# A change to a kernel

A Trainium2 kernel in raw Bass for eight cores. Each change is traced through the code before it is run; then its result is given, and at the end why.

## The inputs

The reference program's inputs, by name, type and shape, before any split over the cores:

~~~text
L0_attn_x: float32 [4, 4096, 1024]
L0_attn_Wd: float32 [1024, 1024]
L0_attn_bd: float32 [1024]
L0_attn_Wi: float32 [1024, 1024]
L0_attn_bi: float32 [1024]
L0_attn_gamma: float32 [1024]
L0_attn_beta: float32 [1024]
L0_ffn_router_w: float32 [1024, 8]
L0_ffn_w1: float32 [8, 1024, 4096]
L0_ffn_b1: float32 [8, 4096]
L0_ffn_w2: float32 [8, 4096, 1024]
L0_ffn_b2: float32 [8, 1024]
L0_ffn_gamma: float32 [8, 1024]
L0_ffn_beta: float32 [8, 1024]
~~~

## The kernel

This version passes the check below. Parts that the changes do not touch are left out, as marked.

~~~python
import numpy as np
from contextlib import ExitStack
import concourse.bass as bass
import concourse.mybir as mybir
from concourse.bass import IndirectOffsetOnAxis
from concourse.bass_utils import run_bass_kernel_spmd
F32 = mybir.dt.float32
BF16 = mybir.dt.bfloat16
I32 = mybir.dt.int32
U32 = mybir.dt.uint32
AF = mybir.ActivationFunctionType
ALU = mybir.AluOpType
AX = mybir.AxisListType
D = 1024
FC = 8
FF = 4096
E = 8
T_ALL = 4096
T_OWN = 2048
ST = 512
NT = T_ALL // ST
OWN0 = NT // 2
NU = T_ALL // 128
NV = T_OWN // 128
U0 = NU - NV
BLK = 128
NB = (2 * T_OWN + E * (BLK - 1)) // BLK
NCH = 4
CH = 8192
NCA = 3
NXR = 6
NID = 8
XB = 6
IDW = 16
BIG = 1 << 20
SEED = float(0x5F3759DF - 0x400000 - 0x80000000)
EPS1 = 1e-5
EPS2 = 1e-6
MAXB = T_OWN // BLK
C_IOTA, C_THR = 0, 8
C_JJ = C_THR + MAXB - 1
C_JV = C_JJ + NB
C_DP = C_JV + NB
C_WC = C_DP + 1
C_TOK = C_WC + NCH
C_P = C_TOK + NV
C_N = C_P + 1
def constants():
    p = np.arange(128, dtype=np.float32)[:, None]
    c = np.zeros((128, C_N), dtype=np.float32)
    c[:, C_IOTA:C_THR] = np.arange(E)
    c[:, C_THR:C_JJ] = BLK * np.arange(1, MAXB)
    c[:, C_JJ:C_JV] = np.arange(NB)
    c[:, C_JV:C_DP] = BLK * np.arange(NB)
    c[:, C_DP:C_WC] = p + T_OWN
    c[:, C_WC:C_TOK] = p + 128 * np.arange(NCH)
    c[:, C_TOK:C_P] = p + 128 * np.arange(NV)
    c[:, C_P:] = p
    return c
def build_nc():
    nc = bass.Bass("TRN2", target_bir_lowering=False)
    def din(name, shape):
        return nc.dram_tensor(name, shape, F32, kind="ExternalInput").ap()
# ... lines 64 to 70 left out
    rw = din("rw", [128, FC * E])
    w1t = din("w1t", [E * NCH * 128, CH])
    w2t = din("w2t", [E * NCH * 128, CH])
    b1t = din("b1t", [128, 32 * E])
    rowt = din("rowt", [E, 3 * D])
    out = nc.dram_tensor("out", [T_OWN + BLK, D], F32, kind="ExternalOutput").ap()
    xn2d = nc.dram_tensor("xn2_scr", [T_OWN + 128, D], BF16, kind="Internal").ap()
    ids = nc.dram_tensor("ids_scr", [E * T_OWN, IDW], F32, kind="Internal").ap()
# ... lines 79 to 83 left out
    def sem(name):
        return stack.enter_context(nc.semaphore(name))
    def sems(name, n):
        return [sem(f"{name}{i}") for i in range(n)]
    def sb(name, shape, dt, scope=stack):
        return scope.enter_context(nc.sbuf_tensor(name, shape, dt))
# ... lines 90 to 93 left out
    idl, xgl, b1l, rowl, yadd = sems("idl", NID), sems("xgl", NXR), sem("b1l"), sem("rowl"), sem("yadd")
    w1l, w2l = sems("w1l", NCH), sems("w2l", NCH)
    xtt, dimm, stt_, rtt, rtr, rnk, cntm = (
        sem("xtt"), sem("dimm"), sem("stt_"), sem("rtt"), sem("rtr"), sem("rnk"), sem("cntm"))
    tT, w1m, w2m = sem("tT"), sem("w1m"), sem("w2m")
    xnd, xte, diev, xxd, xn2, rte, gsg, gel = (
        sem("xnd"), sem("xte"), sem("diev"), sem("xxd"), sem("xn2"), sem("rte"), sem("gsg"), sem("gel"))
# ... lines 101 to 104 left out
    xTe, psv, yv, b1s = sem("xTe"), sem("psv"), sem("yv"), sem("b1s")
    bta = sems("bta", 2)
    zer, p_seq, rsd, st2, idc = sem("zer"), sem("p_seq"), sem("rsd"), sem("st2"), sem("idc")
# ... lines 108 to 118 left out
    mv_s = [sb(f"mv_s{i}", [128, 2], F32) for i in range(2)]
    mv_m = [sb(f"mv_m{i}", [128, 2], F32) for i in range(2)]
    rss = [sb(f"rss{i}", [128, 1], F32) for i in range(2)]
# ... lines 122 to 149 left out
    idxf = sb("idxf", [128, NB], F32)
    idxx = sb("idxx", [128, NB], I32)
    idxrow = sb("idxrow", [128, NB], I32)
    chg = sb("chg", [128, NB], F32)
    wbase = sb("wbase", [128, NB], F32)
    idxw = sb("idxw", [128, NB * NCH], I32)
    idsb = sb("idsb", [128, NB * 2], F32)
    idxt = sb("idxt", [128, NB], I32)
    idxo = sb("idxo", [128, NB], I32)
    bst2 = sb("bst2", [128, 12], F32)
    mv2 = sb("mv2", [128, 2], F32)
    rs2 = sb("rs2", [128, 1], F32)
    v_h = sb("v_h", [128, 1], F32)
    v_t = sb("v_t", [128, 1], F32)
    w1a = sb("w1a", [128, NCA * CH], BF16)
    pall = stack.enter_context(nc.psum_tensor("pall", [128, 4096], F32))
    def bank(i, n=1):
        return pall[:, i * 512:(i + n) * 512]
    ssm = ExitStack()
    wdi_b = sb("wdi_b", [128, 2 * FC * D], BF16, ssm)
# ... lines 170 to 182 left out
    ones_b = sb("ones_b", [128, 128], BF16, ssm)
    rs1 = sb("rs1", [128, NU], F32, ssm)
    nm1 = sb("nm1", [128, NU], F32, ssm)
    rp1 = sb("rp1", [128, NV], F32, ssm)
    st2c = sb("st2c", [128, 2 * NV], F32, ssm)
    tg = sb("tg", [128, NV * 2 * IDW], F32, ssm)
    bd_c = sb("bd_c", [128, FC], F32, ssm)
    bi_c = sb("bi_c", [128, FC], F32, ssm)
    ssm.close()
    ffn = ExitStack()
    w1b = sb("w1b", [128, (NCH - NCA) * CH], BF16, ffn)
    w2sb = sb("w2sb", [128, NCH * CH], BF16, ffn)
    hT = [sb(f"hT_{i}", [128, 32 * BLK], BF16, ffn) for i in range(2)]
    oh = sb("oh", [128, NB * E], F32, ffn)
    b1a = sb("b1a", [128, 32 * E], F32, ffn)
    b1x = sb("b1x", [128, 32 * E], F32, ffn)
    xrow = [sb(f"xrow_{i}", [128, D], BF16, ffn) for i in range(NXR)]
    xT = [sb(f"xT_{i}", [128, FC * BLK], BF16, ffn) for i in range(2)]
    b1c = [sb(f"b1c_{i}", [128, 32], F32, ffn) for i in range(2)]
    tb = [sb(f"tb_{i}", [128, D], F32, ffn) for i in range(2)]
    rowc = sb("rowc", [128, 3 * D], F32, ffn)
    def tokens_psum(v):
        return bank(4 + 2 * (v % 2), 2).rearrange("p (b f) -> p b f", f=512)
    def w1_chunk(c):
        return w1a[:, c * CH:(c + 1) * CH] if c < NCA else w1b[:, (c - NCA) * CH:(c - NCA + 1) * CH]
    def id_of(j):
        return idsb[:, 2 * j:2 * j + 2]
    def up_psum(i):
        return pall[:, (i % 3) * 512:(i % 3) * 512 + BLK]
    with nc.Block() as block:
        @block.sync
        def _(y):
            def load_x(u):
                if u >= XB:
                    y.wait_ge(xnd, u - XB + 1)
                y.dma_start(x1[u % XB][:], ssm_x[u * 128:(u + 1) * 128, :]).then_inc(xl[u % XB], 16)
            def load_xp(v):
                if v >= 4:
                    y.wait_ge(xo[v % 4], 16 * (v // 4))
                    y.wait_ge(xn2, v - 3)
                u = U0 + v
                y.dma_start(xp[v % 4][:], ssm_x[u * 128:(u + 1) * 128, :]).then_inc(xp_ld[v % 4], 16)
            def store_mid(v):
                y.wait_ge(ymid, v + 1)
                y.dma_start(out[v * 128:(v + 1) * 128, :], xp[v % 4][:]).then_inc(xo[v % 4], 16)
            def store_xn2(v):
                y.wait_ge(xn2, v + 1)
                y.dma_start(xn2d[v * 128:(v + 1) * 128, :], xr[v % 3][:]).then_inc(xns[v % 3], 16)
            for u in range(6):
                load_x(u)
            y.wait_ge(zer, 1)
            y.dma_start(ids.rearrange("(p b a) w -> p b (a w)", p=128, b=4),
                        w1a[:, 0:1024].bitcast(F32).unsqueeze(1).to_broadcast([128, 4, 512])
                        ).then_inc(idz, 16)
            y.dma_start(xn2d[T_OWN:T_OWN + 128, :], w1a[:, 0:1024]).then_inc(idz, 16)
            for u in range(6, 10):
                load_x(u)
            for t in range(NU + 7):
                if t == 4:
                    y.wait_ge(gbl, 32)
                    y.dma_start(out[T_OWN:T_OWN + BLK, :], bet_r[:]).then_inc(dmp, 16)
                if t + 10 < NU:
                    load_x(t + 10)
                if 0 <= t - 22 < NV:
                    store_mid(t - 22)
                if 0 <= t - 19 < NV:
                    load_xp(t - 19)
                if 0 <= t - 23 < NV:
                    store_xn2(t - 23)
            y.wait_ge(stt_, NV)
            y.dma_start(b1a[:], b1t).then_inc(b1l, 16)
        @block.gpsimd
        def _(q):
            chain = [0]
            def then(ins):
                ins.then_inc(p_seq, 1)
                chain[0] += 1
                q.wait_ge(p_seq, chain[0])
            def root(of_mv, eps):
                then(q.tensor_scalar(p_h[:], of_mv[:, 1:2], eps, 0.5, ALU.add, ALU.mult))
                then(q.tensor_scalar(p_y[:].bitcast(I32), p_h[:].bitcast(I32), -0.5, SEED,
                                     ALU.mult, ALU.add))
                for i in range(3):
                    if i:
                        then(q.tensor_scalar(p_y[:], p_t[:], 1.5, p_y[:], ALU.subtract, ALU.mult))
                    then(q.tensor_scalar(p_t[:], p_y[:], p_h[:], p_y[:], ALU.mult, ALU.mult))
            def root_of_states(v):
                q.wait_ge(mvs, v + 1)
                root(mv_s[v % 2], EPS1)
                q.tensor_scalar(rss[v % 2][:], p_t[:], 1.5, p_y[:], ALU.subtract, ALU.mult
                                ).then_inc(rsd, 1)
                q.wait_ge(rsd, v + 1)
            def norm_of_xmid(v):
                to = st2c[:, 2 * v:2 * v + 2]
                q.wait_ge(mvm, v + 1)
                root(mv_m[v % 2], EPS1)
                then(q.tensor_scalar(to[:, 0:1], p_t[:], 1.5, p_y[:], ALU.subtract, ALU.mult))
                q.tensor_scalar(to[:, 1:2], mv_m[v % 2][:, 0:1], -1.0, to[:, 0:1],
                                ALU.mult, ALU.mult).then_inc(st2, 1)
            def add_beta(v):
                if v == 0:
                    q.wait_ge(gbl, 32)
                q.wait_ge(xxd, v + 1)
                q.dma_start(xp[v % 4][:], bet_r[:], accum_op=ALU.add
                            ).then_inc(bta[v % 2], 16)
            pair_rows = q.to_reg(E * T_OWN * IDW // 2 - 1)
            slot_rows, own_rows = q.to_reg(E * T_OWN - 1), q.to_reg(T_OWN + 127)
            w_rows, row_rows, out_rows = (
                q.to_reg(E * NCH * 128 - 1), q.to_reg(E - 1), q.to_reg(T_OWN + BLK - 1))
            def scatter_ids(v):
                q.wait_ge(slv, v + 1)
                q.wait_ge(gsg, v + 1)
                for c in range(2):
                    q.indirect_dma_start(
                        ids, IndirectOffsetOnAxis(slot[:, 2 * v + c:2 * v + c + 1], 0),
                        tg[:, (2 * v + c) * IDW:(2 * v + c + 1) * IDW], None, bounds_check=slot_rows,
                        oob_is_err=False).then_inc(scat, 16)
# ... lines 300 to 313 left out
            q.tensor_scalar(slots, slots, cstf[:, C_P:C_N], float(T_OWN), ALU.add, ALU.add).then_inc(zer, 1)
            def first_w2(i):
                q.dma_start(w2sb[:, i * CH:(i + 1) * CH],
                            w2t[i * 128:(i + 1) * 128, :]
                            ).then_inc(w2p[i], 16)
            for t in range(NU + 10):
                if 2 <= t < 2 + 4 * NCA and t % 4 == 2:
                    c = t // 4
                    if c == 0:
                        q.wait_ge(idz, 32)
                    q.wait_ge(dimm, 4 * t)
                    q.dma_start(w1_chunk(c), w1t[c * 128:(c + 1) * 128, :]).then_inc(w1p, 16)
                if 0 <= t - 22 < NV:
                    norm_of_xmid(t - 22)
                if 0 <= t - 21 < NV:
                    root_of_states(t - 21)
                if 0 <= t - 20 < NV:
                    add_beta(t - 20)
                if 0 <= t - 26 < NV:
                    scatter_ids(t - 26)
                if t == NU + 3:
                    q.wait_ge(dimm, 16 * NT)
                    q.dma_start(w1b[:].rearrange("p (c f) -> p c f", c=NCH - NCA),
                                w1t[NCA * 128:NCH * 128, :].rearrange("(c p) f -> p c f", p=128)
                                ).then_inc(w1q, 16)
                    first_w2(0)
                    first_w2(1)
            q.wait_ge(zer, 3)
            def gather_ids(j):
                q.indirect_dma_start(id_of(j), None, pairs, IndirectOffsetOnAxis(idxx[:, j:j + 1], 0),
                                     bounds_check=pair_rows, oob_is_err=False).then_inc(idl[j % NID], 16)
            def gather_x(j):
                q.wait_ge(idl[j % NID], 16 * (j // NID + 1))
                q.tensor_copy(idxt[:, j:j + 1], id_of(j)[:, 1:2]).then_inc(idc, 1)
                q.wait_ge(idc, j + 1)
                if j >= NXR:
                    q.wait_ge(psv, j - NXR + 1)
                q.indirect_dma_start(xrow[j % NXR][:], None, xn2d, IndirectOffsetOnAxis(idxt[:, j:j + 1], 0),
                                     bounds_check=own_rows, oob_is_err=False).then_inc(xgl[j % NXR], 16)
            def gather_rows(j):
                q.indirect_dma_start(rowc[:], None, rowt,
                                     IndirectOffsetOnAxis(idxrow[:, j:j + 1], 0),
                                     bounds_check=row_rows, oob_is_err=False).then_inc(rowl, 16)
            def add_out(j):
                then(q.tensor_scalar(idxo[:, j:j + 1], id_of(j)[:, 1:2], fil[:, j:j + 1],
                                     dump[:, j:j + 1], ALU.mult, ALU.add))
                q.wait_ge(yv, j + 1)
                if j > 0:
                    q.wait_ge(yadd, 16 * j)
                q.indirect_dma_start(out, IndirectOffsetOnAxis(idxo[:, j:j + 1], 0),
                                     tb[j % 2][:], None, bounds_check=out_rows,
                                     compute_op=ALU.add).then_inc(yadd, 16)
            def gather_w(dst, table, signal, j, c):
                at = j * NCH + c
                q.indirect_dma_start(dst, None, table, IndirectOffsetOnAxis(idxw[:, at:at + 1], 0),
                                     bounds_check=w_rows, oob_is_err=False).then_inc(signal, 16)
            def next_w1(i, c):
                if i + 1 < NB:
                    q.wait_ge(w1m, 32 * i + 8 * c + 8)
                    gather_w(w1_chunk(c), w1t, w1l[c], i + 1, c)
            def next_w2(i, c):
                if 1 <= i < NB:
                    q.wait_ge(w2m, NCH * (i - 1) + c + 1)
                    gather_w(w2sb[:, c * CH:(c + 1) * CH], w2t, w2l[c], i, c)
            q.wait_ge(scat, 32 * NV)
            q.wait_ge(tbx, 1)
            for j in range(3):
                gather_ids(j)
            for i in range(4):
                q.wait_ge(xo[i], 16 * (NV // 4))
            for i in range(3):
                q.wait_ge(xns[i], 16 * ((NV - i + 2) // 3))
            q.wait_ge(dmp, 16)
            gather_x(0)
            gather_x(1)
            first_w2(2)
            first_w2(3)
            gather_x(2)
            for j in range(3, NID):
                gather_ids(j)
            q.wait_ge(tbw, 1)
            for i in range(NB + 2):
                for c in range(NCH):
                    next_w1(i, c)
                    if c == 0:
                        if i + 3 < NB:
                            gather_x(i + 3)
                        if i + NID < NB:
                            gather_ids(i + NID)
                    next_w2(i, c)
                    if c == 1:
                        if i >= 2:
                            add_out(i - 2)
                        if 1 <= i <= NB:
                            gather_rows(i - 1)
            q.wait_ge(yadd, 16 * NB)
        @block.tensor
        def _(t):
            def transpose_x(u):
                t.wait_ge(xnd, u + 1)
                if u > 0:
                    t.wait_ge(xte, u)
                if u >= 28:
                    t.wait_ge(rte, u - 27)
                to = bank(0).bitcast(BF16)
                for kk in range(FC):
                    ins = t.transpose(to[:, kk * 128:(kk + 1) * 128],
                                      xn[u % 2][:, kk * 128:(kk + 1) * 128], ident_b[:])
                ins.then_inc(xtt, 1)
            def products(k, m):
                if k == 0:
                    t.wait_ge(wdi[m], 16)
                for which in range(2):
                    i = 16 * k + 2 * m + which
                    if i >= 2:
                        t.wait_ge(diev, i - 1)
                    for kk in range(FC):
                        at = ((m * 2 + which) * FC + kk) * 128
                        ins = t.matmul(bank(1 + i % 2), wdi_b[:, at:at + 128],
                                       xnT[k % 2][:, kk * ST:(kk + 1) * ST],
                                       start=(kk == 0), stop=(kk == FC - 1))
                    ins.then_inc(dimm, 1)
            def transpose_states(v):
                k, s = OWN0 + v // 4, v % 4
                t.wait_ge(scn, 8 * (k + 1))
                if v >= 2:
                    t.wait_ge(ymid, v - 1)
                to = tokens_psum(v)
                for m in range(FC):
                    at = m * ST + s * 128
                    ins = t.transpose(to[:, m // 4, m % 4 * 128:(m % 4 + 1) * 128],
                                      states[k % 2][:, at:at + 128], ident_f[:])
                ins.then_inc(stt_, 1)
            def transpose_xn2(v):
                t.wait_ge(xn2, v + 1)
                t.wait_ge(xte, min(v + 28, NU))
                if v > 0:
                    t.wait_ge(rte, v)
                to = bank(0).bitcast(BF16)
                for kk in range(FC):
                    ins = t.transpose(to[:, kk * 128:(kk + 1) * 128],
                                      xr[v % 3][:, kk * 128:(kk + 1) * 128], ident_b[:])
                ins.then_inc(rtt, 1)
            def route(v):
                t.wait_ge(rte, v + 1)
                for kk in range(FC):
                    ins = t.matmul(pall[:, 3 * 512:3 * 512 + E], xn2T[v % 2][:, kk * 128:(kk + 1) * 128],
                                   rw_b[:, kk * E:(kk + 1) * E], start=(kk == 0), stop=(kk == FC - 1))
                ins.then_inc(rtr, 1)
            def rank(v):
                t.wait_ge(mvv, v + 1)
                if v > 0:
                    t.wait_ge(slv, v)
                to = pall[:, 3 * 512 + 64:3 * 512 + 64 + E]
                ins = t.matmul(to, lower_b[:], mb[v % 2][:], start=True, stop=(v == 0))
                if v > 0:
                    ins = t.matmul(to, ones_b[:], cum[:], start=False, stop=True)
                ins.then_inc(rnk, 1)
            t.wait_ge(idb, 16)
            for u in range(4):
                transpose_x(u)
            for step in range(NU + 9):
                k, s = step // 4, step % 4
                if step < NU:
                    if s == 0:
                        t.wait_ge(xte, 4 * (k + 1))
# ... lines 480 to 490 left out
                if 0 <= step - 23 < NV:
                    transpose_xn2(step - 23)
                if step < NU:
                    products(k, 2 * s + 1)
                if 0 < step < 3:
                    transpose_x(2 * step + 3)
                elif 3 <= step and step + 5 < NU:
                    transpose_x(step + 5)
                if 0 <= step - 20 < NV:
                    transpose_states(step - 20)
            t.wait_ge(slv, NV)
            t.matmul(pall[:, 3 * 512 + 128:3 * 512 + 128 + E], ones_b[:], cum[:],
                     start=True, stop=True).then_inc(cntm, 1)
            def transpose_block(j):
                t.wait_ge(xgl[j % NXR], 16 * (j // NXR + 1))
                if j > 0:
                    t.wait_ge(xTe, j)
                to = bank(3).bitcast(BF16)
                for kk in range(FC):
                    ins = t.transpose(to[:, kk * BLK:(kk + 1) * BLK],
                                      xrow[j % NXR][:, kk * 128:(kk + 1) * 128], ident_b[:])
                ins.then_inc(tT, 1)
            def up(j, c):
                if c == 0:
                    t.wait_ge(xTe, j + 1)
                if j > 0:
                    t.wait_ge(w1l[c], 16 * j)
                elif c == 0:
                    t.wait_ge(w1p, 16 * NCA)
                elif c == NCA:
                    t.wait_ge(w1q, 16)
                w = w1_chunk(c)
                for m in range(8):
                    i = 32 * j + 8 * c + m
                    if i >= 3:
                        t.wait_ge(gel, i - 2)
                    for kk in range(FC):
                        at = (m * FC + kk) * 128
                        ins = t.matmul(up_psum(i), w[:, at:at + 128],
                                       xT[j % 2][:, kk * BLK:(kk + 1) * BLK],
                                       start=(kk == 0), stop=(kk == FC - 1))
                    ins.then_inc(w1m, 1)
            def down(j, c):
                t.wait_ge(gel, 32 * j + 8 * c + 8)
                if c == 0 and j >= 2:
                    t.wait_ge(psv, j - 1)
                if j > 0:
                    t.wait_ge(w2l[c], 16 * j)
                else:
                    t.wait_ge(w2p[c], 16)
                for kk in range(8 * c, 8 * c + 8):
                    for dh in range(2):
                        at = kk * D + dh * 512
                        ins = t.matmul(bank(4 + 2 * (j % 2) + dh), hT[j % 2][:, kk * BLK:(kk + 1) * BLK],
                                       w2sb[:, at:at + 512], start=(kk == 0), stop=(kk == 31))
                ins.then_inc(w2m, 1)
            transpose_block(0)
            for i in range(NB + 1):
                for c in range(NCH):
                    if i < NB:
                        up(i, c)
                    if i > 0:
                        down(i - 1, c)
                    if c == 2 and i + 1 < NB:
                        transpose_block(i + 1)
        @block.scalar
        def _(s):
            s.dma_start(bd_c[:], bd).then_inc(cst, 16)
            s.dma_start(bi_c[:], bi).then_inc(cst, 16)
            s.dma_start(sel_c[:], sel).then_inc(cst, 16)
            s.dma_start(ident_f[:], ident_dram).then_inc(cst, 16)
            s.dma_start(cstf[:], cst_dram).then_inc(cst, 16)
            s.dma_start(gam_r[:], agam[0].partition_broadcast(128)).then_inc(gbl, 16)
            s.dma_start(bet_r[:], abet[0].partition_broadcast(128)).then_inc(gbl, 16)
            s.wait_ge(v_init, 1)
            s.activation(warm[:], ones8[:, 0:1], AF.Sigmoid)
            def norm_x(u):
                s.wait_ge(sts, u // 4 + 1)
                if u >= 2:
                    s.wait_ge(xtt, u - 1)
                s.activation(xn[u % 2][:], x1[u % XB][:], AF.Identity, bias=nm1[:, u:u + 1],
                             scale=rs1[:, u:u + 1]).then_inc(xnd, 1)
            def keep_xT(u):
                k, sub = u // 4, u % 4
                s.wait_ge(xtt, u + 1)
                if k >= 2:
                    s.wait_ge(dimm, 16 * (k - 1))
                s.activation(
                    xnT[k % 2][:].rearrange("p (kk t) -> p kk t", kk=FC)[:, :, sub * 128:(sub + 1) * 128],
                    bank(0).bitcast(BF16).rearrange("p (kk t) -> p kk t", kk=FC), AF.Copy
                ).then_inc(xte, 1)
            def gate(k, m):
                n = 8 * k + m
                s.wait_ge(dimm, 2 * n + 1)
                if n >= 2:
                    s.wait_ge(scn, n - 1)
                s.activation(dec[n % 2][:], bank(1), AF.Sigmoid, bias=bd_c[:, m:m + 1]
                             ).then_inc(diev, 1)
            def injected(k, m):
                n = 8 * k + m
                s.wait_ge(dimm, 2 * n + 2)
                s.activation(inj[n % 2][:], bank(2), AF.Identity, bias=bi_c[:, m:m + 1]
                             ).then_inc(diev, 1)
            def skip_x(v):
                u = U0 + v
                s.wait_ge(xp_ld[v % 4], 16 * (v // 4 + 1))
                s.activation(xp[v % 4][:], xp[v % 4][:], AF.Identity, bias=nm1[:, u:u + 1],
                             scale=rp1[:, v:v + 1]).then_inc(xxd, 1)
            def norm_xmid(v):
                s.wait_ge(st2, v + 1)
                if v >= 3:
                    s.wait_ge(xns[v % 3], 16 * (v // 3))
                    s.wait_ge(rtt, v - 2)
                s.activation(xr[v % 3][:], xp[v % 4][:], AF.Identity,
                             bias=st2c[:, 2 * v + 1:2 * v + 2], scale=st2c[:, 2 * v:2 * v + 1]
                             ).then_inc(xn2, 1)
            def keep_xn2T(v):
                s.wait_ge(rtt, v + 1)
                if v >= 2:
                    s.wait_ge(rtr, v - 1)
                s.activation(xn2T[v % 2][:], bank(0).bitcast(BF16), AF.Copy).then_inc(rte, 1)
            def gates(v):
                if v == 0:
                    s.wait_ge(v_init, 2)
                s.wait_ge(dv, v + 1)
                s.activation(tg[:, 2 * v * IDW:2 * v * IDW + 1], dgap[:, v:v + 1], AF.Sigmoid)
                s.activation(tg[:, (2 * v + 1) * IDW:(2 * v + 1) * IDW + 1], dgap[:, v:v + 1], AF.Sigmoid, scale=-1.0
                             ).then_inc(gsg, 1)
# ... lines 619 to 623 left out
            s.wait_ge(cst, 80)
            for step in range(NU + 9):
                k, sub = step // 4, step % 4
                if step == 2:
                    keep_xT(5)
                elif 2 < step and step + 4 < NU:
                    keep_xT(step + 4)
                if step < NU:
                    gate(k, 2 * sub)
                if 0 <= step - 20 < NV:
                    skip_x(step - 20)
                if step < NU:
                    injected(k, 2 * sub)
                if 0 < step < 3:
                    norm_x(2 * step + 2)
                    keep_xT(2 * step + 2)
                    norm_x(2 * step + 3)
                elif 3 <= step and step + 5 < NU:
                    norm_x(step + 5)
                if 0 <= step - 23 < NV:
                    keep_xn2T(step - 23)
                if step < NU:
                    gate(k, 2 * sub + 1)
                if 0 <= step - 25 < NV:
                    gates(step - 25)
                if step < NU:
                    injected(k, 2 * sub + 1)
                if 0 <= step - 22 < NV:
                    norm_xmid(step - 22)
            s.activation(warm[:], ones8[:, 0:1], AF.Gelu)
            for i in range(NB):
                s.wait_ge(b1s, i + 1)
                if i >= 2:
                    s.wait_ge(w2m, NCH * (i - 1))
                for m in range(32):
                    s.wait_ge(w1m, 32 * i + m + 1)
                    s.activation(hT[i % 2][:, m * BLK:(m + 1) * BLK], up_psum(32 * i + m), AF.Gelu,
                                 bias=b1c[i % 2][:, m:m + 1]).then_inc(gel, 1)
        @block.vector
        def _(v_):
            done = [None]
            count = {}
            def ends(ins, of=v_seq):
                count[of] = count.get(of, 0) + 1
                ins.then_inc(of, 1)
                done[0] = (of, count[of])
            def after():
                v_.wait_ge(*done[0])
            def moments(src, of_bst, to, signal=v_seq):
                after()
                ends(v_.bn_stats(of_bst[:, 0:6], src[:, 0:512]))
                ends(v_.bn_stats(of_bst[:, 6:12], src[:, 512:1024]))
                after()
                ends(v_.bn_aggr(to, of_bst[:]), signal)
            def moments_of_x(u):
                s = u % 4
                v_.wait_ge(xl[u % XB], 16 * (u // XB + 1))
                moments(x1[u % XB], bst, mv_x[:, 2 * s:2 * s + 2])
            def norms_of_x(g):
                m_ = mv_x[:].rearrange("p (s w) -> p s w", w=2)
                rs, nm = rs1[:, 4 * g:4 * g + 4], nm1[:, 4 * g:4 * g + 4]
                after()
                ends(v_.tensor_scalar(n_h[:], m_[:, :, 1], EPS1, 0.5, ALU.add, ALU.mult))
                after()
                ends(v_.tensor_scalar(n_y[:].bitcast(I32), n_h[:].bitcast(I32), -0.5, SEED,
                                      ALU.mult, ALU.add))
                for i in range(3):
# ... lines 691 to 694 left out
                    after()
                    ends(v_.scalar_tensor_tensor(n_y[:] if i < 2 else rs, n_t[:], 1.5, n_y[:],
                                                 ALU.subtract, ALU.mult))
                after()
                if 4 * g >= U0:
                    ends(v_.tensor_scalar(rp1[:, 4 * g - U0:4 * g - U0 + 4], rs, 1.0, None, ALU.add))
                ends(v_.scalar_tensor_tensor(nm, m_[:, :, 0], -1.0, rs, ALU.mult, ALU.mult), sts)
            def scan(k, m):
                n = 8 * k + m
                if k == OWN0 and m == 0:
                    v_.wait_ge(cst, 80)
                    after()
                    ends(v_.tensor_scalar(carry[:], states[(k - 1) % 2][:, ST - 1::ST], sel_c[:, 0:1],
                                          None, ALU.mult))
                    after()
                if m == 0 and k >= OWN0 + 2:
                    v_.wait_ge(stt_, 4 * (k - OWN0 - 1))
                v_.wait_ge(diev, 2 * n + 2)
                if k == 0:
                    first = 0.0
                elif k == OWN0:
                    first = carry[:, m:m + 1]
                else:
                    first = states[(k - 1) % 2][:, m * ST + ST - 1:m * ST + ST]
                ends(v_.tensor_tensor_scan(states[k % 2][:, m * ST:(m + 1) * ST], dec[n % 2][:],
                                           inj[n % 2][:], first, ALU.mult, ALU.add), scn)
            def moments_of_states(v):
                v_.wait_ge(stt_, v + 1)
                src = tokens_psum(v)
                after()
                ends(v_.bn_stats(bst[:, 0:6], src[:, 0]))
                ends(v_.bn_stats(bst[:, 6:12], src[:, 1]))
                after()
                ends(v_.bn_aggr(mv_s[v % 2][:], bst[:]), mvs)
            def mid(v):
                x = xp[v % 4]
                st = tokens_psum(v)
                def pair(a):
                    return a[:].rearrange("p (b f) -> p b f", b=2)
                after()
                ends(v_.scalar_tensor_tensor(st, st, mv_s[v % 2][:, 0:1], pair(gam_r),
                                             ALU.subtract, ALU.mult))
                v_.wait_ge(bta[v % 2], 16 * (v // 2 + 1))
                v_.wait_ge(rsd, v + 1)
                after()
                ends(v_.scalar_tensor_tensor(pair(x), st, rss[v % 2][:], pair(x), ALU.mult, ALU.add),
                     ymid)
                if v >= 2:
                    v_.wait_ge(st2, v - 1)
                moments(x, bst, mv_m[v % 2][:], mvm)
            def choose(v):
                m_ = m12[v % 2][:].rearrange("p (c e) -> p c e", c=2)
                two = ixf[:, 2 * v:2 * v + 2]
                v_.wait_ge(rtr, v + 1)
                ends(v_.tensor_copy(lg[:], pall[:, 3 * 512:3 * 512 + E]), lgv)
                after()
                ends(v_.max(mx[:], lg[:]))
# ... lines 752 to 754 left out
                ends(v_.tensor_copy(two, ix[:, 0:2]))
                ends(v_.tensor_tensor(dgap[:, v:v + 1], mx[:, 0:1], mx[:, 1:2], ALU.subtract), dv)
                after()
                ends(v_.tensor_tensor(m_, cstf[:, C_IOTA:C_IOTA + E].unsqueeze(1).to_broadcast([128, 2, E]),
# ... lines 759 to 761 left out
            def place(v):
# ... lines 763 to 766 left out
                ends(v_.tensor_tensor(
                    r_, pall[:, 3 * 512 + 64:3 * 512 + 64 + E].unsqueeze(1).to_broadcast([128, 2, E]), m_,
                    ALU.mult))
                after()
                ends(v_.tensor_reduce(rsum[:], r_, AX.X, ALU.add))
                after()
                ends(v_.scalar_tensor_tensor(slot[:, 2 * v:2 * v + 2], ixf[:, 2 * v:2 * v + 2],
                                             float(T_OWN), rsum[:], ALU.mult, ALU.add), slv)
            v_.memset(ones_b[:], 1.0)
            v_.memset(ones8[:], 1.0)
            ends(v_.memset(cum[:], 0.0), v_init)
            for u in range(4):
                moments_of_x(u)
            norms_of_x(0)
            for step in range(NU + 10):
                k, s = step // 4, step % 4
                if 0 <= step - 21 < NV:
                    moments_of_states(step - 21)
                if step < NU:
                    scan(k, 2 * s)
                if 0 < step < 3:
                    moments_of_x(2 * step + 6)
                    moments_of_x(2 * step + 7)
                elif 3 <= step and step + 9 < NU:
                    moments_of_x(step + 9)
                if 0 <= step - 24 < NV:
                    choose(step - 24)
                if 0 <= step - 25 < NV:
                    place(step - 25)
                if step < NU:
                    scan(k, 2 * s + 1)
                if 0 <= step - 21 < NV:
# ... lines 799 to 807 left out
                if step == 0:
                    for u in range(4, 8):
                        moments_of_x(u)
                    norms_of_x(1)
                if s == 2 and step + 9 < NU:
                    norms_of_x((step + 9) // 4)
            def by_block(a):
                return a.unsqueeze(1).to_broadcast([128, NB, E])
            def grid(a):
                return a.rearrange("p (j e) -> p j e", e=E)
            scr = hT[1][:].bitcast(F32)
            le, tj = (scr[:, i * NB * E:(i + 1) * NB * E] for i in range(2))
            cmpe = scr[:, 2 * NB * E:2 * NB * E + E * (MAXB - 1)]
            v_.wait_ge(cntm, 1)
            after()
            ends(v_.tensor_copy(cnt[:], pall[:, 3 * 512 + 128:3 * 512 + 128 + E]))
            after()
            ends(v_.tensor_tensor(cmpe.rearrange("p (e i) -> p e i", e=E),
# ... lines 826 to 846 left out
            ends(v_.tensor_tensor(grid(tj), grid(oh[:]), by_block(cnt[:]), ALU.mult))
            ends(v_.scalar_tensor_tensor(r0[:], exj[:], -float(BLK), cstf[:, C_JV:C_DP], ALU.mult, ALU.add))
            after()
            ends(v_.tensor_reduce(nj[:], grid(tj), AX.X, ALU.add))
            ends(v_.scalar_tensor_tensor(row0[:], ej[:], float(T_OWN), r0[:], ALU.mult, ALU.add))
            after()
            ends(v_.tensor_tensor(rem[:], nj[:], r0[:], ALU.subtract))
            ends(v_.tensor_scalar(idxf[:], row0[:], cstf[:, C_P:C_N], float(IDW // 2), ALU.add, ALU.mult))
            after()
            ends(v_.tensor_scalar(inv[:], rem[:], cstf[:, C_P:C_N], None, ALU.is_le))
            after()
            ends(v_.scalar_tensor_tensor(idxx[:], inv[:], float(BIG), idxf[:], ALU.mult, ALU.add), tbx)
            ends(v_.tensor_tensor(chg[:, 1:NB], ej[:, 1:NB], ej[:, 0:NB - 1], ALU.subtract))
            ends(v_.tensor_copy(idxrow[:, 0:1], ej[:, 0:1]))
            after()
# ... lines 862 to 865 left out
            ends(v_.tensor_scalar(dump[:], inv[:], cstf[:, C_DP:C_WC], None, ALU.mult))
            ends(v_.scalar_tensor_tensor(wbase[:, 1:NB], ej[:, 1:NB], float(NCH * 128), chg[:, 1:NB],
                                         ALU.mult, ALU.add))
            after()
            ends(v_.tensor_tensor(
                idxw[:].rearrange("p (j c) -> p j c", c=NCH)[:, 1:NB],
                wbase[:, 1:NB].unsqueeze(2).to_broadcast([128, NB - 1, NCH]),
                cstf[:, C_WC:C_TOK].unsqueeze(1).to_broadcast([128, NB - 1, NCH]), ALU.add), tbw)
            def bias_of(j):
                if j == 0:
                    v_.wait_ge(b1l, 16)
                if j >= 2:
                    v_.wait_ge(gel, 32 * (j - 1))
                after()
                ends(v_.tensor_tensor(b1x[:].rearrange("p (m e) -> p m e", e=E),
                                      b1a[:].rearrange("p (m e) -> p m e", e=E),
                                      oh[:, j * E:(j + 1) * E].unsqueeze(1).to_broadcast([128, 32, E]),
                                      ALU.mult))
                after()
                ends(v_.tensor_reduce(b1c[j % 2][:], b1x[:].rearrange("p (m e) -> p m e", e=E), AX.X,
                                      ALU.add), b1s)
            def keep_block(j):
                v_.wait_ge(tT, j + 1)
                if j >= 2:
                    v_.wait_ge(w1m, 32 * (j - 1))
                ends(v_.tensor_copy(xT[j % 2][:], bank(3).bitcast(BF16)), xTe)
            def residual(j):
                after()
                ends(v_.tensor_tensor(tb[j % 2][:], bank(4 + 2 * (j % 2), 2), rowc[:, 0:D], ALU.add))
                after()
                ends(v_.tensor_tensor(tb[j % 2][:], tb[j % 2][:], xrow[j % NXR][:], ALU.add), psv)
            def normalise(j):
                y = rs2[:]
                moments(tb[j % 2], bst2, mv2[:])
                after()
                ends(v_.tensor_scalar(v_h[:], mv2[:, 1:2], EPS2, 0.5, ALU.add, ALU.mult))
                ends(v_.scalar_tensor_tensor(tb[j % 2][:], tb[j % 2][:], mv2[:, 0:1], rowc[:, D:2 * D],
                                             ALU.subtract, ALU.mult))
                after()
                ends(v_.tensor_scalar(y.bitcast(I32), v_h[:].bitcast(I32), -0.5, SEED, ALU.mult, ALU.add))
                for _ in range(3):
                    after()
                    ends(v_.scalar_tensor_tensor(v_t[:], y, v_h[:], y, ALU.mult, ALU.mult))
                    after()
                    ends(v_.scalar_tensor_tensor(y, v_t[:], 1.5, y, ALU.subtract, ALU.mult))
                after()
                ends(v_.scalar_tensor_tensor(tb[j % 2][:], tb[j % 2][:], y, rowc[:, 2 * D:3 * D], ALU.mult, ALU.add))
                after()
                ends(v_.tensor_scalar(tb[j % 2][:], tb[j % 2][:], id_of(j)[:, 0:1], None, ALU.mult), yv)
            def finish(j):
                v_.wait_ge(w2m, NCH * (j + 1))
                v_.wait_ge(rowl, 16 * (j + 1))
                if j >= 2:
                    v_.wait_ge(yadd, 16 * (j - 1))
                residual(j)
                normalise(j)
            bias_of(0)
            keep_block(0)
            for i in range(NB + 2):
                if i >= 2:
                    finish(i - 2)
                if i + 1 < NB:
                    bias_of(i + 1)
                    keep_block(i + 1)
            after()
    ffn.close()
    stack.close()
    nc.finalize()
    return nc
_NC_CACHE = [None]
def kernel(L0_attn_x, L0_attn_Wd, L0_attn_bd, L0_attn_Wi, L0_attn_bi,
           L0_attn_gamma, L0_attn_beta, L0_ffn_router_w, L0_ffn_w1, L0_ffn_b1,
           L0_ffn_w2, L0_ffn_b2, L0_ffn_gamma, L0_ffn_beta):
    def f32(a):
        return np.asarray(a, dtype=np.float32)
    def columns(a):
        return np.ascontiguousarray(f32(a).reshape(FC, 128).T)
    x = np.ascontiguousarray(f32(L0_attn_x))
    B, T, _ = x.shape
    wdi = np.stack([f32(L0_attn_Wd), f32(L0_attn_Wi)]).reshape(2, FC, 128, FC, 128).transpose(3, 2, 0, 1, 4)
    w1 = f32(L0_ffn_w1).reshape(E, FC, 128, NCH, 8, 128).transpose(0, 3, 2, 4, 1, 5)
    w2 = f32(L0_ffn_w2).reshape(E, NCH, 8, 128, D).transpose(0, 1, 3, 2, 4)
    common = {
        "WdWi": np.ascontiguousarray(wdi).reshape(FC * 128, 2 * D),
# ... lines 950 to 953 left out
        "rw": np.ascontiguousarray(
            f32(L0_ffn_router_w).reshape(FC, 128, E).transpose(1, 0, 2)).reshape(128, FC * E),
        "w1t": np.ascontiguousarray(w1).reshape(E * NCH * 128, CH),
        "w2t": np.ascontiguousarray(w2).reshape(E * NCH * 128, CH),
        "b1t": np.ascontiguousarray(f32(L0_ffn_b1).reshape(E, 32, 128).transpose(2, 1, 0)).reshape(128, 32 * E),
        "rowt": np.ascontiguousarray(
# ... lines 960 to 962 left out
    for c in range(8):
        b, h = c // 2, c % 2
        own = x[b, h * T_OWN:(h + 1) * T_OWN, :]
        prefix = x[b, 0:T_OWN, :] if h == 1 else own
        im = dict(common)
        im["ssm_x"] = np.ascontiguousarray(np.concatenate([prefix, own], axis=0))
        im["sel"] = np.full((128, 1), 1.0 if h == 1 else 0.0, dtype=np.float32)
        in_maps.append(im)
    if _NC_CACHE[0] is None:
# ... lines 972 to 978 left out
~~~

## The check

Each version is built for the chip and then run in the instruction-level simulator with its race detector on. The run must end, and the outputs must be finite and agree with the reference within bounds. A version can fail by a data race, a semaphore race, a deadlock, NaN or inf, wrong values, a read of memory that it has not written, or a refusal by the build. The simulator fills memory that was never written with NaN and refuses most reads of bytes that still belong to an earlier tile.

## Change 1, to the kernel above

~~~diff
--- before.py
+++ after.py
@@ -28,7 +28,9 @@
 NCH = 4
 CH = 8192
 NCA = 3
-NXR = 6
+VR = 10
+UP_BANKS = (0, 1, 2, 6, 7)
+NXR = 7
 NID = 8
 XB = 6
 IDW = 16
@@ -192,7 +194,7 @@
     ffn = ExitStack()
     w1b = sb("w1b", [128, (NCH - NCA) * CH], BF16, ffn)
     w2sb = sb("w2sb", [128, NCH * CH], BF16, ffn)
-    hT = [sb(f"hT_{i}", [128, 32 * BLK], BF16, ffn) for i in range(2)]
+    hT = [sb(f"hT_{i}", [128, 32 * BLK], BF16, ffn) for i in range(3)]
     oh = sb("oh", [128, NB * E], F32, ffn)
     b1a = sb("b1a", [128, 32 * E], F32, ffn)
     b1x = sb("b1x", [128, 32 * E], F32, ffn)
@@ -208,7 +210,7 @@
     def id_of(j):
         return idsb[:, 2 * j:2 * j + 2]
     def up_psum(i):
-        return pall[:, (i % 3) * 512:(i % 3) * 512 + BLK]
+        return pall[:, UP_BANKS[i % 5] * 512:UP_BANKS[i % 5] * 512 + BLK]
     with nc.Block() as block:
         @block.sync
         def _(y):
@@ -325,19 +327,17 @@
                     q.dma_start(w1_chunk(c), w1t[c * 128:(c + 1) * 128, :]).then_inc(w1p, 16)
                 if 0 <= t - 22 < NV:
                     norm_of_xmid(t - 22)
-                if 0 <= t - 21 < NV:
+                if 0 <= t - 21 < VR:
                     root_of_states(t - 21)
                 if 0 <= t - 20 < NV:
                     add_beta(t - 20)
                 if 0 <= t - 26 < NV:
                     scatter_ids(t - 26)
-                if t == NU + 3:
+                if t == NU + 1:
                     q.wait_ge(dimm, 16 * NT)
                     q.dma_start(w1b[:].rearrange("p (c f) -> p c f", c=NCH - NCA),
                                 w1t[NCA * 128:NCH * 128, :].rearrange("(c p) f -> p c f", p=128)
                                 ).then_inc(w1q, 16)
-                    first_w2(0)
-                    first_w2(1)
             q.wait_ge(zer, 3)
             def gather_ids(j):
                 q.indirect_dma_start(id_of(j), None, pairs, IndirectOffsetOnAxis(idxx[:, j:j + 1], 0),
@@ -372,9 +372,9 @@
                     q.wait_ge(w1m, 32 * i + 8 * c + 8)
                     gather_w(w1_chunk(c), w1t, w1l[c], i + 1, c)
             def next_w2(i, c):
-                if 1 <= i < NB:
-                    q.wait_ge(w2m, NCH * (i - 1) + c + 1)
-                    gather_w(w2sb[:, c * CH:(c + 1) * CH], w2t, w2l[c], i, c)
+                if 2 <= i <= NB:
+                    q.wait_ge(w2m, NCH * (i - 2) + c + 1)
+                    gather_w(w2sb[:, c * CH:(c + 1) * CH], w2t, w2l[c], i - 1, c)
             q.wait_ge(scat, 32 * NV)
             q.wait_ge(tbx, 1)
             for j in range(3):
@@ -386,13 +386,13 @@
             q.wait_ge(dmp, 16)
             gather_x(0)
             gather_x(1)
-            first_w2(2)
-            first_w2(3)
             gather_x(2)
+            for i in range(4):
+                first_w2(i)
             for j in range(3, NID):
                 gather_ids(j)
             q.wait_ge(tbw, 1)
-            for i in range(NB + 2):
+            for i in range(NB + 3):
                 for c in range(NCH):
                     next_w1(i, c)
                     if c == 0:
@@ -402,10 +402,10 @@
                             gather_ids(i + NID)
                     next_w2(i, c)
                     if c == 1:
-                        if i >= 2:
-                            add_out(i - 2)
-                        if 1 <= i <= NB:
-                            gather_rows(i - 1)
+                        if i >= 3:
+                            add_out(i - 3)
+                        if 2 <= i <= NB + 1:
+                            gather_rows(i - 2)
             q.wait_ge(yadd, 16 * NB)
         @block.tensor
         def _(t):
@@ -522,8 +522,8 @@
                 w = w1_chunk(c)
                 for m in range(8):
                     i = 32 * j + 8 * c + m
-                    if i >= 3:
-                        t.wait_ge(gel, i - 2)
+                    if i >= 5:
+                        t.wait_ge(gel, i - 4)
                     for kk in range(FC):
                         at = (m * FC + kk) * 128
                         ins = t.matmul(up_psum(i), w[:, at:at + 128],
@@ -532,8 +532,8 @@
                     ins.then_inc(w1m, 1)
             def down(j, c):
                 t.wait_ge(gel, 32 * j + 8 * c + 8)
-                if c == 0 and j >= 2:
-                    t.wait_ge(psv, j - 1)
+                if c == 0 and j >= 1:
+                    t.wait_ge(psv, j)
                 if j > 0:
                     t.wait_ge(w2l[c], 16 * j)
                 else:
@@ -541,16 +541,16 @@
                 for kk in range(8 * c, 8 * c + 8):
                     for dh in range(2):
                         at = kk * D + dh * 512
-                        ins = t.matmul(bank(4 + 2 * (j % 2) + dh), hT[j % 2][:, kk * BLK:(kk + 1) * BLK],
+                        ins = t.matmul(bank(4 + dh), hT[j % 3][:, kk * BLK:(kk + 1) * BLK],
                                        w2sb[:, at:at + 512], start=(kk == 0), stop=(kk == 31))
                 ins.then_inc(w2m, 1)
             transpose_block(0)
-            for i in range(NB + 1):
+            for i in range(NB + 2):
                 for c in range(NCH):
                     if i < NB:
                         up(i, c)
-                    if i > 0:
-                        down(i - 1, c)
+                    if i >= 2:
+                        down(i - 2, c)
                     if c == 2 and i + 1 < NB:
                         transpose_block(i + 1)
         @block.scalar
@@ -653,11 +653,11 @@
             s.activation(warm[:], ones8[:, 0:1], AF.Gelu)
             for i in range(NB):
                 s.wait_ge(b1s, i + 1)
-                if i >= 2:
-                    s.wait_ge(w2m, NCH * (i - 1))
+                if i >= 3:
+                    s.wait_ge(w2m, NCH * (i - 2))
                 for m in range(32):
                     s.wait_ge(w1m, 32 * i + m + 1)
-                    s.activation(hT[i % 2][:, m * BLK:(m + 1) * BLK], up_psum(32 * i + m), AF.Gelu,
+                    s.activation(hT[i % 3][:, m * BLK:(m + 1) * BLK], up_psum(32 * i + m), AF.Gelu,
                                  bias=b1c[i % 2][:, m:m + 1]).then_inc(gel, 1)
         @block.vector
         def _(v_):
@@ -726,6 +726,18 @@
                 ends(v_.bn_stats(bst[:, 6:12], src[:, 1]))
                 after()
                 ends(v_.bn_aggr(mv_s[v % 2][:], bst[:]), mvs)
+            def root_of_states(v):
+                y = rs2[:]
+                after()
+                ends(v_.tensor_scalar(v_h[:], mv_s[v % 2][:, 1:2], EPS1, 0.5, ALU.add, ALU.mult))
+                after()
+                ends(v_.tensor_scalar(y.bitcast(I32), v_h[:].bitcast(I32), -0.5, SEED, ALU.mult, ALU.add))
+                for i in range(3):
+                    after()
+                    ends(v_.scalar_tensor_tensor(v_t[:], y, v_h[:], y, ALU.mult, ALU.mult))
+                    after()
+                    ends(v_.scalar_tensor_tensor(y if i < 2 else rss[v % 2][:], v_t[:], 1.5, y,
+                                                 ALU.subtract, ALU.mult))
             def mid(v):
                 x = xp[v % 4]
                 st = tokens_psum(v)
@@ -735,7 +747,8 @@
                 ends(v_.scalar_tensor_tensor(st, st, mv_s[v % 2][:, 0:1], pair(gam_r),
                                              ALU.subtract, ALU.mult))
                 v_.wait_ge(bta[v % 2], 16 * (v // 2 + 1))
-                v_.wait_ge(rsd, v + 1)
+                if v < VR:
+                    v_.wait_ge(rsd, v + 1)
                 after()
                 ends(v_.scalar_tensor_tensor(pair(x), st, rss[v % 2][:], pair(x), ALU.mult, ALU.add),
                      ymid)
@@ -782,6 +795,8 @@
                 k, s = step // 4, step % 4
                 if 0 <= step - 21 < NV:
                     moments_of_states(step - 21)
+                    if step - 21 >= VR:
+                        root_of_states(step - 21)
                 if step < NU:
                     scan(k, 2 * s)
                 if 0 < step < 3:
@@ -891,9 +906,10 @@
                 ends(v_.tensor_copy(xT[j % 2][:], bank(3).bitcast(BF16)), xTe)
             def residual(j):
                 after()
-                ends(v_.tensor_tensor(tb[j % 2][:], bank(4 + 2 * (j % 2), 2), rowc[:, 0:D], ALU.add))
-                after()
-                ends(v_.tensor_tensor(tb[j % 2][:], tb[j % 2][:], xrow[j % NXR][:], ALU.add), psv)
+                ends(v_.tensor_tensor(tb[j % 2][:], bank(4, 2), xrow[j % NXR][:], ALU.add), psv)
+                v_.wait_ge(rowl, 16 * (j + 1))
+                after()
+                ends(v_.tensor_tensor(tb[j % 2][:], tb[j % 2][:], rowc[:, 0:D], ALU.add))
             def normalise(j):
                 y = rs2[:]
                 moments(tb[j % 2], bst2, mv2[:])
@@ -914,16 +930,15 @@
                 ends(v_.tensor_scalar(tb[j % 2][:], tb[j % 2][:], id_of(j)[:, 0:1], None, ALU.mult), yv)
             def finish(j):
                 v_.wait_ge(w2m, NCH * (j + 1))
-                v_.wait_ge(rowl, 16 * (j + 1))
                 if j >= 2:
                     v_.wait_ge(yadd, 16 * (j - 1))
                 residual(j)
                 normalise(j)
             bias_of(0)
             keep_block(0)
-            for i in range(NB + 2):
-                if i >= 2:
-                    finish(i - 2)
+            for i in range(NB + 3):
+                if i >= 3:
+                    finish(i - 3)
                 if i + 1 < NB:
                     bias_of(i + 1)
                     keep_block(i + 1)
~~~

### Trace

1. The hunks in order.
 - Constants: VR=10, UP_BANKS=(0,1,2,6,7), NXR 6 to 7 (xrow, xgl).
 - hT goes from 2 to 3 buffers, so later ffn tensors move up.
 - up_psum takes five banks.
 - GpSimd: root_of_states only for v<10; the w1b load moves from t=35 to t=33; first_w2(0) and (1) move after gather_x(2).
 - next_w2, add_out and gather_rows run one trip later; the loop has NB+3 trips.
 - PE: up waits gel i-4; down waits psv j, uses banks 4 and 5 only and hT[j%3], and lags two trips.
 - ScalarE: hT[i%3], w2m wait from i=3.
 - VectorE: new root_of_states for v>=10, mid waits rsd only for v<10, residual is reordered, the rowl wait moves, finish lags three trips.

2. Up banks. Product i shares a bank with i-5. `t.wait_ge(gel, i - 4)` means Gelus 0 to i-5 have ended. At i=5: gel 1, bank 0 read. At i=8, bank 6 again: gel 4, so product 3 was read. Last, i=32*39-1=1247: gel 1243, product 1242 read. The set avoids bank 3 (block transposes) and banks 4 and 5 (down).

3. First use of banks 6 and 7. Does product 3 hit bank 6 while VectorE still handles tokens_psum(15)? up(0,0) first waits xTe 1, set by keep_block(0), which stands on the VectorE queue after every mid and after cntm work with `after()` waits between. Moreover gather_x(0) waited on all xo stores, which follow ymid. Closed. The same chain covers down(0) in banks 4 and 5 against v=14.

4. Single down accumulator. down(j,0) waits psv j, meaning residuals 0 to j-1 have read banks 4 and 5. psv now sits on the first residual add, `bank(4, 2), xrow[j % NXR][:]`, which is the sole reader of both. The operands are one PSUM fp32 and one SBUF bf16 of 1024 columns each; the Trainium skill's PSUM page limits a VectorE instruction to one PSUM tensor input, and this has one. Legal.

5. Does that wait close a cycle? Trip i on PE: down(i-2,0) needs psv i-2, so finish(i-3) at VectorE trip i. That needs w2m 4(i-2), which PE trip i-1 gives, and yadd 16(i-4), from add_out(i-5) at GpSimd trip i-2. Before it VectorE did keep_block(i), needing transpose_block(i) from PE trip i-1. With i=3: finish(0) needs w2m 4 from PE trip 2; psv 1 then lets down(1,0) go at trip 3. With i=40 (NB=39): down(38,0) needs psv 38, finish(37) at VectorE trip 40. No cycle.

6. GpSimd trip i. next_w1(i,0) needs up(i,0); gather_x(i+3) needs psv i-3, given by VectorE trip i-1; next_w2(i,0) needs down(i-2,0), in PE trip i; add_out(i-3) needs yv i-2, from finish(i-3). That finish needs rowl 16(i-2): gather_rows(i-3) was issued at GpSimd trip i-1. At i=3: rows(0) at trip 2. At i=41: add_out(38), rows(38) issued at trip 40. PE's up(i,0) and up(i,1) do not need anything behind add_out of trip i, since weights came in trip i-1. Closed.

7. rowc reuse. gather_rows(i-2) follows add_out(i-3), which waited yv i-2, so normalise(i-3) no longer reads rowc. The rowl wait in residual comes before the row add and before normalise's two other reads. Closed.

8. w2sb. next_w2(2,c) waits w2m c+1 (down(0,c)) and loads block 1; the last, i=39, waits w2m 148+c+1 and loads block 38. down(j,c) waits w2l 16*j: j=1 needs one load. Counts agree.

9. hT. Gelu of block i overwrites block i-3's slot and waits w2m 4(i-2), hence downs 0 to i-3. At i=3: w2m 4, which PE reaches at trip 2. down waits gel 32j+8c+8 before reading. bias_of(j) still waits gel for b1c[j%2], and xT[j%2] still waits w1m. Closed.

10. xrow. Slot j%7 was used by j-7; wait psv j-6 means that residual has read it, and its transpose came earlier. At j=7: psv 1. The xgl target uses j//NXR with seven semaphores, so it matches.
 - tb: residual(j) waits yadd 16(j-1), thus add_out(j-2). Closed.

11. VectorE root_of_states. v_h, v_t, rs2 are in the outer stack, and before the ffn phase VectorE alone uses them. Each dependent instruction has `after()`, which the Trainium skill's VectorE page requires for same-engine reads. The first after() waits on mvs of bn_aggr. The instructions repeat normalise's forms. rss[0] at v=10 was last written by GpSimd for v=8; mid(8) waited rsd 9. rss[1] at v=11: mid(9) waited rsd 10.
 - The mid call is presumably in a left-out part (lines 799 to 807), under a printed `step - 21` guard that fits it. mid reads rss after later VectorE waits; that queue is strict FIFO, and mv_s already travels this way.
 - GpSimd's root for mv_s[v%2] is covered by the same rsd waits; at v>=10 it no longer reads mv_s.

12. w1b at t=33. It waits dimm 16*8=128, all products. w1b takes the first 16 KiB of wdi_b's 32 KiB, since both are the first tensor of their scope. Can PE reach 128 while GpSimd stands there? Products end at PE step 31; VectorE step 31 needs bta and st2 counts that GpSimd gave by t=31, and ScalarE norm_xmid(9) needs st2 10 from t=31. Closed. first_w2 is only later, so its bytes are safer; down(0) waits w2p[c].

13. Space and aliasing. ffn grows by 8192+2048=10240 bytes to 148960; with w1a 49152 it is 198112 of about 212992 bytes. Other outer tensors are partly left out; the total cannot be formed.
 - oh moves from byte 98304 of the scope to 106496, b1a from 99552 to 107744. b1a is loaded after stt_ 16, a wait that suits bytes of states. Whether the new bytes still lie in states depends on lines 170 to 182, which are left out. xrow is guarded by xo, xns, scat and dmp before its first gather. oh follows cntm. This stays open without printed evidence of harm.

14. Forecast. No printed line gives a fault. The riskiest new access is down(j) in the only accumulator, closed by `t.wait_ge(psv, j)` with psv on the add that reads both banks. The remainder is the unseen layout: first a race of b1a or oh with a live tensor, then a space refusal. A pass is expected.

Verdict before the run: it passes the check (chance of passing: 80 in 100).

### Result

The version passed the check. It also gave the right result on a Trainium2 chip.

## Why change 1 passed

A near version failed with a data race:

~~~text
PsumBankConflict: PSUM bank conflict (core 0): Activation READ(pall) and the earlier PE WRITE(pall) both use PSUM bank 0, partitions 0-31, and nothing orders them: the earlier instruction is PE instruction #1733 and engine Activation is only synchronized with PE instructions through #1712.
Prior Instruction I-3974 :  PE Matmult out=[dt.float32@pall_set+128:[[4096, 128], [1, 128]]] in=[dt.bfloat16@xT_0_set+512:[[1024, 128], [1, 128]], dt.bfloat16@w1a_set+3584:[[24576, 128], [1, 128]]] start_tensor_calc=False stop_tensor_calc=False tile_size=(128, 128) tile_position=(0, 0) 
[cut]
~~~

From that version to this one (the hunks that bear on the fault; one other is left out):

~~~diff
--- before.py
+++ after.py
@@ -30,4 +30,5 @@
 NCA = 3
 VR = 10
+UP_BANKS = (0, 1, 2, 6, 7)
 NXR = 7
 NID = 8
@@ -210,5 +211,5 @@
         return idsb[:, 2 * j:2 * j + 2]
     def up_psum(i):
-        return pall[:, (i % 3) * 512 + (i // 3 % 2) * BLK:(i % 3) * 512 + (i // 3 % 2 + 1) * BLK]
+        return pall[:, UP_BANKS[i % 5] * 512:UP_BANKS[i % 5] * 512 + BLK]
     with nc.Block() as block:
         @block.sync
@@ -522,6 +523,6 @@
                 for m in range(8):
                     i = 32 * j + 8 * c + m
-                    if i >= 6:
-                        t.wait_ge(gel, i - 5)
+                    if i >= 5:
+                        t.wait_ge(gel, i - 4)
                     for kk in range(FC):
                         at = (m * FC + kk) * 128
@@ -532,6 +533,6 @@
             def down(j, c):
                 t.wait_ge(gel, 32 * j + 8 * c + 8)
-                if c == 0 and j >= 2:
-                    t.wait_ge(psv, j - 1)
+                if c == 0 and j >= 1:
+                    t.wait_ge(psv, j)
                 if j > 0:
                     t.wait_ge(w2l[c], 16 * j)
@@ -541,5 +542,5 @@
                     for dh in range(2):
                         at = kk * D + dh * 512
-                        ins = t.matmul(bank(4 + 2 * (j % 2) + dh), hT[j % 3][:, kk * BLK:(kk + 1) * BLK],
+                        ins = t.matmul(bank(4 + dh), hT[j % 3][:, kk * BLK:(kk + 1) * BLK],
                                        w2sb[:, at:at + 512], start=(kk == 0), stop=(kk == 31))
                 ins.then_inc(w2m, 1)
@@ -906,7 +907,8 @@
             def residual(j):
                 after()
-                ends(v_.tensor_tensor(tb[j % 2][:], bank(4 + 2 * (j % 2), 2), rowc[:, 0:D], ALU.add))
-                after()
-                ends(v_.tensor_tensor(tb[j % 2][:], tb[j % 2][:], xrow[j % NXR][:], ALU.add), psv)
+                ends(v_.tensor_tensor(tb[j % 2][:], bank(4, 2), xrow[j % NXR][:], ALU.add), psv)
+                v_.wait_ge(rowl, 16 * (j + 1))
+                after()
+                ends(v_.tensor_tensor(tb[j % 2][:], tb[j % 2][:], rowc[:, 0:D], ALU.add))
             def normalise(j):
                 y = rs2[:]
~~~

The place most easily broken is the lookahead in the up products. With `UP_BANKS[i % 5]`, product i takes the bank of product i-5, and `t.wait_ge(gel, i - 4)` holds it until Gelu i-5 has read that bank. Product 5 waits for gel 1, so Gelu 0 is done with bank 0.

The near version ran six slots in three banks: i and i-3 used two 128-column slots of one bank, but the wait `gel, i - 5` covered only i-6. The message fits exactly. The write at `pall_set+128` with `w1a_set+3584` is product 3 (m=3, kk=4, (24+4)*128=3584), in the second slot of bank 0. It lies 21 matmuls after product 0's last one, and 1733-21=1712, the point through which Activation was synchronized. The reader is therefore likely Gelu 0, which had waited for w1m 1 only.

The rule comes from the message and from the Trainium skill's PSUM page: conflicts count by bank and quadrant, so disjoint columns do not help.

Banks 6 and 7 are free because `down` now uses `bank(4 + dh)` alone. That single accumulator is kept right by `t.wait_ge(psv, j)`, with psv on the one add that reads both banks.

The trace in hindsight. The forecast was right. Step 2 decided it: the distance of five between products sharing a bank matches the wait on gel, a match that the near version lacked. Step 14 ranked the down accumulator as riskiest; steps 4 and 5 close that too. Step 11 rested on left-out lines for the call of `mid`, and step 13 on the unseen scope layout. The pass settles for this version the open doubts of step 13, a race on `b1a` or `oh` and a lack of space. The stated chip run gave the right result as well.

To carry over. When a change deepens a PSUM rotation, check that the wait distance is at most the number of distinct banks, not of column slots, and that any borrowed bank's earlier user has been moved off it or is ordered by waits.
